# Start-up phase rework: weight loads, weight transposes, weight-maximum reduction and the prologue's instruction order

A Trainium2 kernel in raw Bass, reviewed for correctness before it was run.

## The reference

~~~python
import numpy as np
import jax
import jax.numpy as jnp
def _softmax(x, axis=-1):
    return jax.nn.softmax(x, axis=axis)
def _gelu(x):
    return jax.nn.gelu(x, approximate=True)
def _silu(x):
    return jax.nn.silu(x)
def _sigmoid(x):
    return jax.nn.sigmoid(x)
def _layernorm(x, axis=-1, eps=1e-05):
    m = jnp.mean(x, axis=axis, keepdims=True)
    v = jnp.var(x, axis=axis, keepdims=True)
    return (x - m) / jnp.sqrt(v + eps)
def _scatter_add(tgt, idx, src, axis=0):
    return tgt.at[idx].add(src)
def _segment_sum(src, seg, n):
    return jax.ops.segment_sum(src, seg, n)
kernel_name = 'mk_adj_preln_d1_adj_r2_e262c9'
def setup_inputs(seed: int=0):
    np.random.seed(seed)
    _w = jnp.asarray
    def _rec_inputs():
        import jax
        import jax.numpy as jnp
        _gk = jax.random.key(seed)
        x = -0.0002422 + 1 * jax.random.normal(jax.random.fold_in(_gk, 1), (64, 128, 512), jnp.float32)
        _w = (1.0 + jnp.arange(128, dtype=jnp.float32)) ** (-0.5)
        _w = _w / _w.mean()
        _pij = jnp.clip(0.03125 * _w[:, None] * _w[None, :], 0.0, 1.0)
        _a = jax.random.uniform(jax.random.fold_in(_gk, 2), (64, 128, 128)) < _pij
        adj = _a.astype(jnp.int32)
        return (x, adj)
    x, adj = _rec_inputs()
    def _L0_gnn_setup():
        import jax, jax.numpy as jnp
        import numpy as np
        IN_DIM = 512
        OUT_DIM = 512
        BATCH = 128
        NUM_OBJS = 100
        key = jax.random.key(seed)
        k1, k2, k3, k4, k5 = jax.random.split(key, 5)
        stdv = 1.0 / np.sqrt(OUT_DIM)
        feature = jax.random.normal(k1, (BATCH, NUM_OBJS, IN_DIM), dtype=jnp.float32)
        graph = jax.random.randint(k2, (BATCH, NUM_OBJS, NUM_OBJS), 0, 2, dtype=jnp.int32)
        weight = jax.random.uniform(k3, (IN_DIM, OUT_DIM), dtype=jnp.float32, minval=-stdv, maxval=stdv)
        wq = jax.random.uniform(k4, (IN_DIM, OUT_DIM), dtype=jnp.float32, minval=-stdv, maxval=stdv)
        wk = jax.random.uniform(k5, (IN_DIM, OUT_DIM), dtype=jnp.float32, minval=-stdv, maxval=stdv)
        return {'feature': feature, 'graph': graph, 'weight': weight, 'wq': wq, 'wk': wk}
    _L0_gnn_all = _L0_gnn_setup()
    _L0_gnn_in = {k: v for k, v in _L0_gnn_all.items() if k in ('weight', 'wq', 'wk')}
    del _L0_gnn_all
    return {'x': x, 'adj': adj, 'L0_gnn_weight': _L0_gnn_in['weight'], 'L0_gnn_wq': _L0_gnn_in['wq'], 'L0_gnn_wk': _L0_gnn_in['wk']}
def reference(x, adj, L0_gnn_weight, L0_gnn_wq, L0_gnn_wk):
    import jax
    import jax.numpy as jnp
    def _L0_gnn_ref(feature, graph, weight, wq, wk):
        import jax, jax.numpy as jnp
        import numpy as np
        IN_DIM = 512
        OUT_DIM = 512
        BATCH = 128
        NUM_OBJS = 100
        output = jnp.einsum('bni,io->bno', feature, weight)
        q = jnp.einsum('bni,io->bno', feature, wq)
        k = jnp.einsum('bni,io->bno', feature, wk)
        alpha = jnp.einsum('bno,bmo->bnm', q, k)
        alpha = jnp.maximum(alpha, 0.0) * (graph != 0).astype(alpha.dtype)
        alpha = jax.nn.softmax(alpha, axis=1)
        return jnp.einsum('bnm,bmo->bno', alpha, output)
    h = jnp.maximum(_layernorm(x, axis=-1), 0.0)
    x = x + _L0_gnn_ref(h, adj, L0_gnn_weight, L0_gnn_wq, L0_gnn_wk)
    return x
_drawn_inputs = setup_inputs
def setup_inputs(seed=0):
    import zlib
    import numpy as np
    out = dict(_drawn_inputs(seed))
    spreads = {}
    factors = {}
    for name, (base, spread) in spreads.items():
        noise = np.random.default_rng([zlib.crc32(name.encode()), seed]).standard_normal(out[name].shape)
        drawn = base * np.exp(spread * noise) if base else spread * noise
        out[name] = jnp.asarray(drawn.astype(out[name].dtype))
    for name, factor in factors.items():
        out[name] = (out[name] * factor).astype(out[name].dtype)
    return out
~~~

## The kernel before

This version passed the check below.

~~~python
import concourse.bass as bass
from concourse import mybir
from contextlib import ExitStack
def graph_attention_kernel(nc, x, adj, weight, wq, wk, out):
    F32, F16, BF16, I32 = mybir.dt.float32, mybir.dt.float16, mybir.dt.bfloat16, mybir.dt.int32
    ALU = mybir.AluOpType
    ACT = mybir.ActivationFunctionType
    AX = mybir.AxisListType
    B, N, D = x.shape
    K = D // N
    GB = 4
    G = B // GB
    UNROLL = 4
    TURNS = (G - 2) // UNROLL
    REST = range(1 + TURNS * UNROLL, G)
    LAST = G - 1
    SCALE_STEPS = 7
    EPS = 1e-5
    MASKED = -2.0 ** 127
    P_SCALE = 2.0 ** 14
    EXP_MASK = 0x7F800000
    INV_BITS = float(0x7F000000)
    assert N == 128 and D == 512 and B % GB == 0 and TURNS > 1 and len(REST) >= 2
    def later(g):
        return not (isinstance(g, int) and g == 0)
    def use_m(k):
        return k
    def use_v(g, b):
        return (8 + 12 * g if later(g) else K) + b
    def use_t(g, c):
        return (12 * g if later(g) else 2 * K) + c
    def use_out(g, b):
        return 12 * g + b + (12 if isinstance(g, int) and g == LAST else 16)
    def hi_v(g, b):
        return (8 + 8 * g if later(g) else K) + b
    def hi_t(g, c):
        return (4 + 8 * g if later(g) else 2 * K) + c
    x_dram = x.rearrange("b n d -> n b d")
    adj_dram = adj.rearrange("b n m -> n b m")
    out_dram = out.rearrange("b n d -> n b d")
    ctx = ExitStack()
    with ctx:
        def sb(name, shape, dt):
            return ctx.enter_context(nc.sbuf_tensor(name, shape, dt))
        def pb(name, shape, dt):
            return ctx.enter_context(nc.psum_tensor(name, shape, dt))
        def sem(name):
            return ctx.enter_context(nc.semaphore(name))
        x_sb = sb("x_sb", [N, UNROLL, GB, D], F32)
        adj_sb = sb("adj_sb", [N, 2, GB, N], I32)
        mask = sb("mask", [N, 2, GB, N], BF16)
        h = sb("h", [N, GB, D], F32)
        hT_hi = sb("hT_hi", [N, 2, K, GB, N], F16)
        hT_lo = sb("hT_lo", [N, 2, K, GB, N], F16)
        tT_hi = sb("tT_hi", [N, K, GB, N], F16)
        tT_lo = sb("tT_lo", [N, K, GB, N], F16)
        v_hi = sb("v_hi", [N, GB, D], F16)
        v_lo = sb("v_lo", [N, GB, D], F16)
        w_sb = sb("w_sb", [N, K, D], F32)
        wq_sb = sb("wq_sb", [N, K, D], F32)
        wk_sb = sb("wk_sb", [N, K, D], F32)
        wqT = sb("wqT", [N, K, D], F32)
        wkT = sb("wkT", [N, K, D], F32)
        w_hi = sb("w_hi", [N, K, D], F16)
        w_lo = sb("w_lo", [N, K, D], F16)
        m_hi = sb("m_hi", [N, K, D], F16)
        m_lo = sb("m_lo", [N, K, D], F16)
        ident = sb("ident", [N, N], F32)
        ident_bf = sb("ident_bf", [N, N], BF16)
        w_max = sb("w_max", [N, 3], F32)
        w_top = sb("w_top", [N, 3], F32)
        w_top2 = sb("w_top2", [N, 3], F32)
        pow2 = sb("pow2", [N, 3], F32)
        ipow2 = sb("ipow2", [N, 3], F32)
        w_scale = sb("w_scale", [N, 1], F32)
        m_scale = sb("m_scale", [N, 1], F32)
        s_unscale = sb("s_unscale", [N, 1], F32)
        out_unscale = sb("out_unscale", [N, 1], F32)
        raw_stats = sb("raw_stats", [N, GB, 6], F32)
        mean_var = sb("mean_var", [N, GB, 2], F32)
        eps = sb("eps", [N, GB], F32)
        minus_one = sb("minus_one", [N, GB], F32)
        minus_half = sb("minus_half", [N, GB], F32)
        var_eps = sb("var_eps", [N, GB], F32)
        neg_mean = sb("neg_mean", [N, GB], F32)
        rstd = sb("rstd", [N, GB], F32)
        shift = sb("shift", [N, GB], F32)
        row_max = sb("row_max", [N, GB], F32)
        row_top = sb("row_top", [N, GB], F32)
        below_max = sb("below_max", [N, GB, N], F32)
        exps = sb("exps", [N, GB, N], F32)
        row_sum = sb("row_sum", [N, GB], F32)
        row_sum_s = sb("row_sum_s", [N, GB], F32)
        row_inv = sb("row_inv", [N, GB], F32)
        probs = sb("probs", [N, GB, N], F32)
        p_hi = sb("p_hi", [N, GB, N], F16)
        p_lo = sb("p_lo", [N, GB, N], F16)
        bank = [pb(f"bank{k}", [N, D], F32) for k in range(4)]
        t_bank = [pb(f"t_bank{k}", [N, K, N], F32) for k in range(2)]
        s_bank = pb("s_bank", [N, GB, N], F32)
        start_bank = [t_bank[0], t_bank[1], s_bank, pb("spare_bank", [N, K, N], F32)]
        x_loaded = [sem(f"x_loaded{s}") for s in range(UNROLL)]
        adj_loaded = [sem(f"adj_loaded{s}") for s in range(2)]
        stored = [sem(f"stored{s}") for s in range(UNROLL)]
        w_loaded = sem("w_loaded")
        wq_loaded = [sem(f"wq_loaded{r}") for r in range(K)]
        wk_loaded = sem("wk_loaded")
        ident_zeroed = sem("ident_zeroed")
        consts_made = sem("consts_made")
        ident_made = sem("ident_made")
        ident_bf_made = sem("ident_bf_made")
        w_maxed = sem("w_maxed")
        w_reduced = sem("w_reduced")
        scale_step = sem("scale_step")
        w_hi_made = sem("w_hi_made")
        w_split = sem("w_split")
        wT_filled = sem("wT_filled")
        wT_copied_act = sem("wT_copied_act")
        wT_copied_vec = sem("wT_copied_vec")
        filled = sem("filled")
        hi_made = sem("hi_made")
        emptied = sem("emptied")
        stats_taken = sem("stats_taken")
        meanvar_made = sem("meanvar_made")
        ln_step = sem("ln_step")
        rstd_made = sem("rstd_made")
        h_made = sem("h_made")
        hT_filled = sem("hT_filled")
        hT_hi_made = sem("hT_hi_made")
        hT_emptied = sem("hT_emptied")
        mask_made = sem("mask_made")
        scores_filled = sem("scores_filled")
        max_found = sem("max_found")
        max_clamped = sem("max_clamped")
        scores_read = sem("scores_read")
        exp_made = sem("exp_made")
        sum_made = sem("sum_made")
        sum_scaled = sem("sum_scaled")
        inv_made = sem("inv_made")
        probs_made = sem("probs_made")
        p_split = sem("p_split")
        block = ctx.enter_context(nc.Block())
        @block.sync
        def _(sp):
            def load_x(g, s):
                sp.dma_start(x_sb[:, s], x_dram[:, bass.ds(g * GB, GB), :]).then_inc(x_loaded[s], 16)
            def load_adj(g, s):
                sp.dma_start(adj_sb[:, s], adj_dram[:, bass.ds(g * GB, GB), :]).then_inc(adj_loaded[s], 16)
            def group(i, j, more_x=True, more_adj=True):
                g = i * UNROLL + j
                if more_x:
                    sp.wait_ge(stored[(j - 1) % UNROLL], (i + (j > 0)) * (16 * GB))
                    load_x(g + UNROLL - 1, (j - 1) % UNROLL)
                if more_adj:
                    sp.wait_ge(mask_made, g + 1)
                    load_adj(g + 2, j % 2)
                for b in range(GB):
                    sp.wait_ge(emptied, use_out(g, b) + 1)
                    sp.dma_start(out_dram[:, bass.ds(g * GB + b, 1), :], x_sb[:, j, b:b + 1]).then_inc(stored[j], 16)
            for r in range(K):
                sp.dma_start(wq_sb[:, r], wq[r * N:(r + 1) * N, :]).then_inc(wq_loaded[r], 16)
            load_x(0, 0)
            load_adj(0, 0)
            load_x(1, 1)
            load_adj(1, 1)
            load_x(2, 2)
            load_x(3, 3)
            group(0, 0, more_x=False)
            with sp.Fori(0, TURNS) as i:
                for j in range(1, UNROLL + 1):
                    group(i + j // UNROLL, j % UNROLL)
            for g in REST:
                group(g // UNROLL, g % UNROLL, more_x=False, more_adj=g + 2 < G)
            for s in range(UNROLL):
                sp.wait_ge(stored[s], 16 * B // UNROLL)
        @block.gpsimd
        def _(pool):
            nc.gpsimd.memset(ident[:], 0.0).then_inc(ident_zeroed, 1)
            nc.gpsimd.memset(ident_bf[:], 0.0).then_inc(ident_zeroed, 1)
            nc.gpsimd.memset(eps[:], EPS).then_inc(consts_made, 1)
            nc.gpsimd.memset(minus_one[:], -1.0).then_inc(consts_made, 1)
            nc.gpsimd.memset(minus_half[:], -0.5).then_inc(consts_made, 1)
            pool.wait_ge(ident_zeroed, 2)
            for t, s in ((ident, ident_made), (ident_bf, ident_bf_made)):
                nc.gpsimd.affine_select(out=t[:], in_=t[:], compare_op=ALU.not_equal, fill=1.0, base=0,
                                        pattern=[[-1, N]], channel_multiplier=1).then_inc(s, 1)
            def layernorm_scales(g):
                pool.wait_ge(meanvar_made, GB * g + GB)
                if later(g):
                    pool.wait_ge(h_made, GB * g)
                nc.gpsimd.tensor_tensor(var_eps[:], mean_var[:, :, 1], eps[:], ALU.add).then_inc(ln_step, 1)
                nc.gpsimd.tensor_tensor(neg_mean[:], mean_var[:, :, 0], minus_one[:], ALU.mult).then_inc(ln_step, 1)
                pool.wait_ge(ln_step, 3 * g + 2)
                nc.gpsimd.tensor_tensor(rstd[:], var_eps[:], minus_half[:], ALU.pow).then_inc(ln_step, 1)
                pool.wait_ge(ln_step, 3 * g + 3)
                nc.gpsimd.tensor_tensor(shift[:], neg_mean[:], rstd[:], ALU.mult).then_inc(rstd_made, 1)
            def normalise(g):
                inv = row_inv[:].unsqueeze(2).to_broadcast([N, GB, N])
                pool.wait_ge(inv_made, g + 1)
                nc.gpsimd.tensor_tensor(probs[:], exps[:], inv, ALU.mult).then_inc(probs_made, 1)
                if later(g):
                    pool.wait_ge(filled, use_out(g - 1, GB - 1) + 1)
                nc.gpsimd.tensor_tensor(p_hi[:], exps[:], inv, ALU.mult).then_inc(probs_made, 1)
                pool.wait_ge(probs_made, 2 * g + 2)
                nc.gpsimd.tensor_tensor(p_lo[:], probs[:], p_hi[:], ALU.subtract).then_inc(p_split, 1)
            pool.wait_ge(consts_made, 3)
            layernorm_scales(0)
            pool.wait_ge(w_maxed, 3)
            nc.gpsimd.partition_all_reduce(w_top[:], w_max[:], N, bass.bass_isa.ReduceOp.max).then_inc(w_reduced, 1)
            layernorm_scales(1)
            layernorm_scales(2)
            normalise(0)
            with pool.Fori(0, TURNS) as i:
                for j in range(1, UNROLL + 1):
                    normalise(i * UNROLL + j)
                    layernorm_scales(i * UNROLL + j + 2)
            for g in REST:
                normalise(g)
                if g + 2 < G:
                    layernorm_scales(g + 2)
        @block.scalar
        def _(act):
            act.dma_start(wk_sb[:], wk.rearrange("(k p) d -> p k d", p=N)).then_inc(wk_loaded, 16)
            act.dma_start(w_sb[:], weight.rearrange("(k p) d -> p k d", p=N)).then_inc(w_loaded, 16)
            def normalise_h(g, s, b):
                act.wait_ge(rstd_made, g + 1)
                if later(g):
                    act.wait_ge(hT_filled, GB * (g - 1) + b + 1)
                nc.scalar.activation(h[:, b], x_sb[:, s, b], ACT.Relu, bias=shift[:, b:b + 1],
                                     scale=rstd[:, b:b + 1]).then_inc(h_made, 1)
            def hi_of_hT(g, j, b):
                act.wait_ge(hT_filled, GB * g + b + 1)
                nc.scalar.activation(hT_hi[:, j % 2, :, b, :], t_bank[b % 2][:], ACT.Copy).then_inc(hT_hi_made, 1)
            def hi_of_v(g, b):
                act.wait_ge(filled, use_v(g, b) + 1)
                nc.scalar.activation(v_hi[:, b], bank[b][:], ACT.Copy).then_inc(hi_made, 1)
            def hi_of_t(g, c):
                act.wait_ge(filled, use_t(g, c) + 1)
                nc.scalar.activation(tT_hi[:, c], bank[c][:].rearrange("p (b n) -> p b n", b=GB),
                                     ACT.Copy).then_inc(hi_made, 1)
            def exponentials(g):
                act.wait_ge(scores_read, g + 1)
                if later(g):
                    act.wait_ge(p_split, g)
                nc.scalar.activation(exps[:], below_max[:], ACT.Exp, scale=s_unscale[:]).then_inc(exp_made, 1)
            def group(i, j, nxt=True, nxt2=True):
                g = i * UNROLL + j
                s2 = (j + 2) % UNROLL
                exponentials(g)
                for b in range(GB):
                    hi_of_v(g, b)
                    if nxt2 and b == 2:
                        normalise_h(g + 2, s2, 0)
                        normalise_h(g + 2, s2, 1)
                if nxt2:
                    normalise_h(g + 2, s2, 2)
                    normalise_h(g + 2, s2, 3)
                for c in range(K):
                    if nxt:
                        hi_of_t(g + 1, c)
                    if nxt2:
                        hi_of_hT(g + 2, j, c)
            for k in range(K):
                act.wait_ge(wT_filled, k + 1)
                nc.scalar.activation(wqT[:, k], bank[k][:], ACT.Copy).then_inc(wT_copied_act, 1)
            for b in range(GB):
                normalise_h(0, 0, b)
            for b in range(2):
                hi_of_hT(0, 0, b)
            act.wait_ge(scale_step, SCALE_STEPS)
            nc.scalar.activation(w_hi[:], w_sb[:], ACT.Copy, scale=w_scale[:]).then_inc(w_hi_made, 1)
            for k in range(K):
                act.wait_ge(filled, use_m(k) + 1)
                nc.scalar.activation(m_hi[:, k], bank[k][:], ACT.Copy, scale=m_scale[:]).then_inc(hi_made, 1)
                if k < 2:
                    hi_of_hT(0, 0, k + 2)
            for b in range(2):
                hi_of_v(0, b)
            for b in range(2):
                normalise_h(1, 1, b)
                hi_of_v(0, b + 2)
            for b in range(2, GB):
                normalise_h(1, 1, b)
            for c in range(K):
                hi_of_t(0, c)
                hi_of_hT(1, 1, c)
            exponentials(0)
            normalise_h(2, 2, 0)
            normalise_h(2, 2, 1)
            for c in range(K):
                hi_of_t(1, c)
                hi_of_hT(2, 0, c)
                if c < 2:
                    normalise_h(2, 2, c + 2)
            with act.Fori(0, TURNS) as i:
                for j in range(1, UNROLL + 1):
                    group(i + j // UNROLL, j % UNROLL)
            for g in REST:
                group(g // UNROLL, g % UNROLL, nxt=g + 1 < G, nxt2=g + 2 < G)
        @block.vector
        def _(vec):
            def stats(g, s, loads, b):
                if b == 0:
                    vec.wait_ge(x_loaded[s], 16 * loads)
                    if later(g):
                        vec.wait_ge(rstd_made, g)
                nc.vector.bn_stats(raw_stats[:, b], x_sb[:, s, b]).then_inc(stats_taken, 1)
            def mean_variance(g, b):
                nc.vector.bn_aggr(mean_var[:, b], raw_stats[:, b]).then_inc(meanvar_made, 1)
            def lo_of_hT(g, j, b):
                vec.wait_ge(hT_hi_made, GB * g + b + 1)
                nc.vector.tensor_tensor(hT_lo[:, j % 2, :, b, :], t_bank[b % 2][:], hT_hi[:, j % 2, :, b, :],
                                        ALU.subtract).then_inc(hT_emptied, 1)
            def lo_of_v(g, b):
                vec.wait_ge(hi_made, hi_v(g, b) + 1)
                nc.vector.tensor_tensor(v_lo[:, b], bank[b][:], v_hi[:, b], ALU.subtract).then_inc(emptied, 1)
            def lo_of_t(g, c):
                vec.wait_ge(hi_made, hi_t(g, c) + 1)
                nc.vector.tensor_tensor(tT_lo[:, c], bank[c][:].rearrange("p (b n) -> p b n", b=GB), tT_hi[:, c],
                                        ALU.subtract).then_inc(emptied, 1)
            def make_mask(g, s, loads):
                vec.wait_ge(adj_loaded[s], 16 * loads)
                if not isinstance(g, int) or g > 1:
                    vec.wait_ge(scores_filled, g - 1)
                nc.vector.tensor_scalar(mask[:, s], adj_sb[:, s], 0.0, MASKED, ALU.is_equal,
                                        ALU.mult).then_inc(mask_made, 1)
            def softmax_shift(g):
                vec.wait_ge(scores_filled, g + 1)
                nc.vector.tensor_reduce(row_max[:], s_bank[:], AX.X, ALU.max).then_inc(max_found, 1)
                vec.wait_ge(max_found, g + 1)
                nc.vector.tensor_scalar(row_top[:], row_max[:], 0.0, None, ALU.max).then_inc(max_clamped, 1)
                vec.wait_ge(max_clamped, g + 1)
                nc.vector.scalar_tensor_tensor(below_max[:], s_bank[:], 0.0,
                                               row_top[:].unsqueeze(2).to_broadcast([N, GB, N]),
                                               ALU.max, ALU.subtract).then_inc(scores_read, 1)
            def softmax_sum(g):
                vec.wait_ge(exp_made, g + 1)
                nc.vector.tensor_reduce(row_sum[:], exps[:], AX.X, ALU.add).then_inc(sum_made, 1)
                vec.wait_ge(sum_made, g + 1)
                nc.vector.tensor_scalar(row_sum_s[:], row_sum[:], 1.0 / P_SCALE, None,
                                        ALU.mult).then_inc(sum_scaled, 1)
                vec.wait_ge(sum_scaled, g + 1)
                if later(g):
                    vec.wait_ge(probs_made, 2 * g)
                nc.vector.reciprocal(row_inv[:], row_sum_s[:]).then_inc(inv_made, 1)
            def residual(g, j, b):
                vec.wait_ge(filled, use_out(g, b) + 1)
                nc.vector.scalar_tensor_tensor(x_sb[:, j, b], bank[b][:], out_unscale[:], x_sb[:, j, b],
                                               ALU.mult, ALU.add).then_inc(emptied, 1)
            def group(i, j, nxt=True, nxt2=True):
                g = i * UNROLL + j
                def stats2(b):
                    stats(g + 2, (j + 2) % UNROLL, i + (j + 2) // UNROLL + 1, b)
                if nxt2:
                    stats2(0)
                    vec.wait_ge(stats_taken, GB * (g + 2) + 1)
                if nxt:
                    make_mask(g + 1, (j + 1) % 2, i * (UNROLL // 2) + (j + 1) // 2 + 1)
                if nxt2:
                    mean_variance(g + 2, 0)
                softmax_shift(g)
                if nxt2:
                    stats2(1)
                    vec.wait_ge(stats_taken, GB * (g + 2) + 2)
                lo_of_v(g, 0)
                if nxt2:
                    mean_variance(g + 2, 1)
                softmax_sum(g)
                if nxt2:
                    stats2(2)
                    stats2(3)
                    vec.wait_ge(stats_taken, GB * (g + 2) + 4)
                lo_of_v(g, 1)
                if nxt2:
                    mean_variance(g + 2, 2)
                    mean_variance(g + 2, 3)
                lo_of_v(g, 2)
                lo_of_v(g, 3)
                for c in range(K):
                    if nxt:
                        lo_of_t(g + 1, c)
                    if nxt2:
                        lo_of_hT(g + 2, j, c)
                for b in range(GB):
                    residual(g, j, b)
            def stats_all(g, s, b):
                stats(g, s, 1, b)
                vec.wait_ge(stats_taken, GB * g + b + 1)
                mean_variance(g, b)
            def weight_max(w, col):
                nc.vector.tensor_reduce(w_max[:, col:col + 1], w[:].rearrange("p k d -> p (k d)"), AX.X, ALU.max,
                                        apply_absolute_value=True).then_inc(w_maxed, 1)
            for r in range(K):
                vec.wait_ge(wq_loaded[r], 16)
            weight_max(wq_sb, 1)
            for k in range(K):
                vec.wait_ge(wT_filled, K + k + 1)
                nc.vector.tensor_copy(wkT[:, k].rearrange("p (r n) -> p r n", r=K),
                                      start_bank[k][:]).then_inc(wT_copied_vec, 1)
            for b in range(GB):
                stats_all(0, 0, b)
            vec.wait_ge(wk_loaded, 16)
            weight_max(wk_sb, 2)
            vec.wait_ge(w_loaded, 16)
            weight_max(w_sb, 0)
            for b in range(2):
                lo_of_hT(0, 0, b)
            vec.wait_ge(w_reduced, 1)
            nc.vector.tensor_scalar(w_top2[:], w_top[:], 2.0 ** -60, 2.0 ** 60, ALU.max,
                                    ALU.min).then_inc(scale_step, 1)
            vec.wait_ge(scale_step, 1)
            nc.vector.tensor_scalar(pow2[:].bitcast(I32), w_top2[:].bitcast(I32), EXP_MASK, None,
                                    ALU.bitwise_and).then_inc(scale_step, 1)
            vec.wait_ge(scale_step, 2)
            nc.vector.tensor_scalar(ipow2[:].bitcast(I32), pow2[:].bitcast(I32), -1.0, INV_BITS, ALU.mult,
                                    ALU.add).then_inc(scale_step, 1)
            vec.wait_ge(scale_step, 3)
            nc.vector.tensor_scalar(w_scale[:], ipow2[:, 0:1], 32.0, None, ALU.mult).then_inc(scale_step, 1)
            nc.vector.scalar_tensor_tensor(m_scale[:], ipow2[:, 1:2], 16.0 / D, ipow2[:, 2:3], ALU.mult,
                                           ALU.mult).then_inc(scale_step, 1)
            nc.vector.tensor_scalar(out_unscale[:], pow2[:, 0:1], 1.0 / (32.0 * P_SCALE), None,
                                    ALU.mult).then_inc(scale_step, 1)
            nc.vector.scalar_tensor_tensor(s_unscale[:], pow2[:, 1:2], D / 16.0, pow2[:, 2:3], ALU.mult,
                                           ALU.mult).then_inc(scale_step, 1)
            vec.wait_ge(scale_step, SCALE_STEPS)
            for k in range(K):
                if k == 2:
                    vec.wait_ge(w_hi_made, 1)
                    nc.vector.scalar_tensor_tensor(w_lo[:], w_sb[:], w_scale[:], w_hi[:], ALU.mult,
                                                   ALU.subtract).then_inc(w_split, 1)
                vec.wait_ge(hi_made, k + 1)
                nc.vector.scalar_tensor_tensor(m_lo[:, k], bank[k][:], m_scale[:], m_hi[:, k], ALU.mult,
                                               ALU.subtract).then_inc(emptied, 1)
                if k < 2:
                    lo_of_hT(0, 0, k + 2)
            make_mask(0, 0, 1)
            for b in range(GB):
                stats_all(1, 1, b)
            for b in range(GB):
                lo_of_v(0, b)
            for c in range(K):
                lo_of_t(0, c)
                lo_of_hT(1, 1, c)
                stats_all(2, 2, c)
            make_mask(1, 1, 1)
            softmax_shift(0)
            for c in range(K):
                lo_of_t(1, c)
                lo_of_hT(2, 0, c)
                if c == 0:
                    softmax_sum(0)
            for b in range(GB):
                residual(0, 0, b)
            with vec.Fori(0, TURNS) as i:
                for j in range(1, UNROLL + 1):
                    group(i + j // UNROLL, j % UNROLL)
            for g in REST:
                group(g // UNROLL, g % UNROLL, nxt=g + 1 < G, nxt2=g + 2 < G)
        @block.tensor
        def _(pe):
            def transpose_h(g, b, n):
                pe.wait_ge(h_made, GB * g + b + 1)
                if n is not None:
                    pe.wait_ge(hT_emptied, n - 1)
                for k in range(K):
                    last = nc.tensor.transpose(t_bank[b % 2][:, k], h[:, b, k * N:(k + 1) * N], ident[:])
                last.then_inc(hT_filled, 1)
            def product_t(g, s, c):
                pe.wait_ge(emptied, use_t(g, c) - 3)
                for k in range(K):
                    mh = m_hi[:, k, c * N:(c + 1) * N]
                    ml = m_lo[:, k, c * N:(c + 1) * N]
                    nc.tensor.matmul(bank[c][:], mh, hT_hi[:, s, k], start=k == 0, stop=False)
                    nc.tensor.matmul(bank[c][:], mh, hT_lo[:, s, k], start=False, stop=False)
                    last = nc.tensor.matmul(bank[c][:], ml, hT_hi[:, s, k], start=False, stop=k == K - 1)
                last.then_inc(filled, 1)
            def product_v(g, s, b):
                pe.wait_ge(emptied, use_v(g, b) - 3)
                for k in range(K):
                    nc.tensor.matmul(bank[b][:], hT_hi[:, s, k, b], w_hi[:, k], start=k == 0, stop=False)
                    nc.tensor.matmul(bank[b][:], hT_hi[:, s, k, b], w_lo[:, k], start=False, stop=False)
                    last = nc.tensor.matmul(bank[b][:], hT_lo[:, s, k, b], w_hi[:, k], start=False, stop=k == K - 1)
                last.then_inc(filled, 1)
            def scores(g, s):
                pe.wait_ge(emptied, use_t(g, K - 1) + 1)
                pe.wait_ge(mask_made, g + 1)
                if later(g):
                    pe.wait_ge(scores_read, g)
                for b in range(GB):
                    o = s_bank[:, b]
                    nc.tensor.matmul(o, mask[:, s, b], ident_bf[:], start=True, stop=False)
                    for k in range(K):
                        nc.tensor.matmul(o, hT_hi[:, s, k, b], tT_hi[:, k, b], start=False, stop=False)
                        nc.tensor.matmul(o, hT_hi[:, s, k, b], tT_lo[:, k, b], start=False, stop=False)
                        last = nc.tensor.matmul(o, hT_lo[:, s, k, b], tT_hi[:, k, b], start=False, stop=k == K - 1)
                last.then_inc(scores_filled, 1)
            def product_out(g, b):
                if b == 0:
                    pe.wait_ge(p_split, g + 1)
                pe.wait_ge(emptied, use_out(g, b) - 3)
                nc.tensor.matmul(bank[b][:], p_hi[:, b], v_hi[:, b], start=True, stop=False)
                nc.tensor.matmul(bank[b][:], p_hi[:, b], v_lo[:, b], start=False, stop=False)
                nc.tensor.matmul(bank[b][:], p_lo[:, b], v_hi[:, b], start=False, stop=True).then_inc(filled, 1)
            def group(i, j, nxt=True, nxt2=True):
                g = i * UNROLL + j
                scores(g, j % 2)
                for b in range(GB):
                    product_v(g, j % 2, b)
                if nxt:
                    pe.wait_ge(hT_emptied, GB * g + 2 * GB)
                for c in range(K):
                    if nxt:
                        product_t(g + 1, (j + 1) % 2, c)
                    if nxt2:
                        transpose_h(g + 2, c, GB * (g + 2) + c)
                for b in range(GB):
                    product_out(g, b)
            def product_m(c):
                for k in range(K):
                    last = nc.tensor.matmul(bank[c][:], wqT[:, k, c * N:(c + 1) * N], wkT[:, k], start=k == 0,
                                            stop=k == K - 1)
                last.then_inc(filled, 1)
            pe.wait_ge(ident_made, 1)
            for r in range(K):
                pe.wait_ge(wq_loaded[r], 16)
                for k in range(K):
                    last = nc.tensor.transpose(bank[k][:, r * N:(r + 1) * N], wq_sb[:, r, k * N:(k + 1) * N], ident[:])
                    if r == K - 1:
                        last.then_inc(wT_filled, 1)
            pe.wait_ge(wk_loaded, 16)
            for k in range(K):
                for r in range(K):
                    last = nc.tensor.transpose(start_bank[k][:, r], wk_sb[:, r, k * N:(k + 1) * N], ident[:])
                last.then_inc(wT_filled, 1)
            pe.wait_ge(wT_copied_act, K)
            pe.wait_ge(wT_copied_vec, K)
            product_m(0)
            product_m(1)
            transpose_h(0, 0, None)
            transpose_h(0, 1, None)
            product_m(2)
            transpose_h(0, 2, 2)
            transpose_h(0, 3, 3)
            product_m(3)
            pe.wait_ge(w_split, 1)
            for b in range(GB):
                pe.wait_ge(hT_emptied, b + 1)
                product_v(0, 0, b)
            for c in range(K):
                product_t(0, 0, c)
                transpose_h(1, c, GB + c)
            pe.wait_ge(ident_bf_made, 1)
            scores(0, 0)
            pe.wait_ge(hT_emptied, 2 * GB)
            for c in range(K):
                product_t(1, 1, c)
                transpose_h(2, c, 2 * GB + c)
            for b in range(GB):
                product_out(0, b)
            with pe.Fori(0, TURNS) as i:
                for j in range(1, UNROLL + 1):
                    group(i + j // UNROLL, j % UNROLL)
            for g in REST:
                group(g // UNROLL, g % UNROLL, nxt=g + 1 < G, nxt2=g + 2 < G)
_INS = ["x", "adj", "L0_gnn_weight", "L0_gnn_wq", "L0_gnn_wk"]
def kernel(**inputs):
    import numpy as _np
    import concourse.bacc as _bacc
    from concourse import mybir as _mybir
    from concourse.bass_utils import run_bass_kernel_spmd as _run
    nc = _bacc.Bacc("TRN2", target_bir_lowering=False, num_devices=1)
    arrays, args = {}, []
    for name in _INS:
        a = _np.ascontiguousarray(inputs[name])
        arrays[f"in_{name}"] = a
        args.append(nc.dram_tensor(f"in_{name}", a.shape, _mybir.dt.from_np(a.dtype), kind="ExternalInput").ap())
    shape = inputs["x"].shape
    args.append(nc.dram_tensor("out_h", shape, _mybir.dt.float32, kind="ExternalOutput").ap())
    graph_attention_kernel(nc, *args)
    r = _run(nc, [arrays], core_ids=[0])
    return r.results[0]["out_h"]
~~~

## The change

The change shortens the prologue before the steady loop. `wk` is loaded in four row blocks like `wq`, and each block's transposes fill one PSUM bank, so ScalarE and VectorE can empty a bank while the next block is still loading. The absolute maxima of `wq` and `wk` are taken per block into a `[N, 3, K]` tile, reduced over partitions in one GpSimd call, then folded to three values on VectorE. The `weight` load moves to the sync queue. The group-1 mask, the group-2 statistics and one group-2 normalisation are reordered to fill waiting time.

~~~diff
--- before.py
+++ after.py
@@ -13,9 +13,9 @@
     UNROLL = 4
     TURNS = (G - 2) // UNROLL
     REST = range(1 + TURNS * UNROLL, G)
     LAST = G - 1
-    SCALE_STEPS = 7
+    SCALE_STEPS = 8
     EPS = 1e-5
     MASKED = -2.0 ** 127
     P_SCALE = 2.0 ** 14
     EXP_MASK = 0x7F800000
@@ -58,17 +58,18 @@
         v_lo = sb("v_lo", [N, GB, D], F16)
         w_sb = sb("w_sb", [N, K, D], F32)
         wq_sb = sb("wq_sb", [N, K, D], F32)
         wk_sb = sb("wk_sb", [N, K, D], F32)
-        wqT = sb("wqT", [N, K, D], F32)
-        wkT = sb("wkT", [N, K, D], F32)
+        wqT = sb("wqT", [N, K, K, N], F32)
+        wkT = sb("wkT", [N, K, K, N], F32)
         w_hi = sb("w_hi", [N, K, D], F16)
         w_lo = sb("w_lo", [N, K, D], F16)
         m_hi = sb("m_hi", [N, K, D], F16)
         m_lo = sb("m_lo", [N, K, D], F16)
         ident = sb("ident", [N, N], F32)
         ident_bf = sb("ident_bf", [N, N], BF16)
-        w_max = sb("w_max", [N, 3], F32)
+        w_max = sb("w_max", [N, 3, K], F32)
+        w_maxs = sb("w_maxs", [N, 3, K], F32)
         w_top = sb("w_top", [N, 3], F32)
         w_top2 = sb("w_top2", [N, 3], F32)
         pow2 = sb("pow2", [N, 3], F32)
         ipow2 = sb("ipow2", [N, 3], F32)
@@ -103,9 +104,9 @@
         adj_loaded = [sem(f"adj_loaded{s}") for s in range(2)]
         stored = [sem(f"stored{s}") for s in range(UNROLL)]
         w_loaded = sem("w_loaded")
         wq_loaded = [sem(f"wq_loaded{r}") for r in range(K)]
-        wk_loaded = sem("wk_loaded")
+        wk_loaded = [sem(f"wk_loaded{r}") for r in range(K)]
         ident_zeroed = sem("ident_zeroed")
         consts_made = sem("consts_made")
         ident_made = sem("ident_made")
         ident_bf_made = sem("ident_bf_made")
@@ -159,8 +160,9 @@
                     sp.dma_start(out_dram[:, bass.ds(g * GB + b, 1), :], x_sb[:, j, b:b + 1]).then_inc(stored[j], 16)
             for r in range(K):
                 sp.dma_start(wq_sb[:, r], wq[r * N:(r + 1) * N, :]).then_inc(wq_loaded[r], 16)
             load_x(0, 0)
+            sp.dma_start(w_sb[:], weight.rearrange("(k p) d -> p k d", p=N)).then_inc(w_loaded, 16)
             load_adj(0, 0)
             load_x(1, 1)
             load_adj(1, 1)
             load_x(2, 2)
@@ -204,10 +206,11 @@
                 pool.wait_ge(probs_made, 2 * g + 2)
                 nc.gpsimd.tensor_tensor(p_lo[:], probs[:], p_hi[:], ALU.subtract).then_inc(p_split, 1)
             pool.wait_ge(consts_made, 3)
             layernorm_scales(0)
-            pool.wait_ge(w_maxed, 3)
-            nc.gpsimd.partition_all_reduce(w_top[:], w_max[:], N, bass.bass_isa.ReduceOp.max).then_inc(w_reduced, 1)
+            pool.wait_ge(w_maxed, 2 * K + 1)
+            nc.gpsimd.partition_all_reduce(w_maxs[:].rearrange("p w k -> p (w k)"),
+                                           w_max[:].rearrange("p w k -> p (w k)"), N, bass.bass_isa.ReduceOp.max).then_inc(w_reduced, 1)
             layernorm_scales(1)
             layernorm_scales(2)
             normalise(0)
             with pool.Fori(0, TURNS) as i:
@@ -219,10 +222,10 @@
                 if g + 2 < G:
                     layernorm_scales(g + 2)
         @block.scalar
         def _(act):
-            act.dma_start(wk_sb[:], wk.rearrange("(k p) d -> p k d", p=N)).then_inc(wk_loaded, 16)
-            act.dma_start(w_sb[:], weight.rearrange("(k p) d -> p k d", p=N)).then_inc(w_loaded, 16)
+            for r in range(K):
+                act.dma_start(wk_sb[:, r], wk[r * N:(r + 1) * N, :]).then_inc(wk_loaded[r], 16)
             def normalise_h(g, s, b):
                 act.wait_ge(rstd_made, g + 1)
                 if later(g):
                     act.wait_ge(hT_filled, GB * (g - 1) + b + 1)
@@ -259,11 +262,12 @@
                     if nxt:
                         hi_of_t(g + 1, c)
                     if nxt2:
                         hi_of_hT(g + 2, j, c)
-            for k in range(K):
-                act.wait_ge(wT_filled, k + 1)
-                nc.scalar.activation(wqT[:, k], bank[k][:], ACT.Copy).then_inc(wT_copied_act, 1)
+            for r in range(K):
+                act.wait_ge(wT_filled, 2 * r + 1)
+                nc.scalar.activation(wqT[:, :, r], bank[r][:].rearrange("p (k n) -> p k n", k=K),
+                                     ACT.Copy).then_inc(wT_copied_act, 1)
             for b in range(GB):
                 normalise_h(0, 0, b)
             for b in range(2):
                 hi_of_hT(0, 0, b)
@@ -283,10 +287,10 @@
                 normalise_h(1, 1, b)
             for c in range(K):
                 hi_of_t(0, c)
                 hi_of_hT(1, 1, c)
+            normalise_h(2, 2, 0)
             exponentials(0)
-            normalise_h(2, 2, 0)
             normalise_h(2, 2, 1)
             for c in range(K):
                 hi_of_t(1, c)
                 hi_of_hT(2, 0, c)
@@ -386,36 +390,35 @@
             def stats_all(g, s, b):
                 stats(g, s, 1, b)
                 vec.wait_ge(stats_taken, GB * g + b + 1)
                 mean_variance(g, b)
-            def weight_max(w, col):
-                nc.vector.tensor_reduce(w_max[:, col:col + 1], w[:].rearrange("p k d -> p (k d)"), AX.X, ALU.max,
-                                        apply_absolute_value=True).then_inc(w_maxed, 1)
+            def weight_max(w, out, axes):
+                nc.vector.tensor_reduce(out, w, axes, ALU.max, apply_absolute_value=True).then_inc(w_maxed, 1)
             for r in range(K):
                 vec.wait_ge(wq_loaded[r], 16)
-            weight_max(wq_sb, 1)
-            for k in range(K):
-                vec.wait_ge(wT_filled, K + k + 1)
-                nc.vector.tensor_copy(wkT[:, k].rearrange("p (r n) -> p r n", r=K),
-                                      start_bank[k][:]).then_inc(wT_copied_vec, 1)
+                weight_max(wq_sb[:, r], w_max[:, 1, r:r + 1], AX.X)
+                vec.wait_ge(wk_loaded[r], 16)
+                weight_max(wk_sb[:, r], w_max[:, 2, r:r + 1], AX.X)
+                vec.wait_ge(wT_filled, 2 * r + 2)
+                nc.vector.tensor_copy(wkT[:, :, r], start_bank[r][:]).then_inc(wT_copied_vec, 1)
             for b in range(GB):
                 stats_all(0, 0, b)
-            vec.wait_ge(wk_loaded, 16)
-            weight_max(wk_sb, 2)
             vec.wait_ge(w_loaded, 16)
-            weight_max(w_sb, 0)
+            weight_max(w_sb[:], w_max[:, 0], AX.X)
             for b in range(2):
                 lo_of_hT(0, 0, b)
             vec.wait_ge(w_reduced, 1)
+            nc.vector.tensor_reduce(w_top[:], w_maxs[:], AX.X, ALU.max).then_inc(scale_step, 1)
+            vec.wait_ge(scale_step, 1)
             nc.vector.tensor_scalar(w_top2[:], w_top[:], 2.0 ** -60, 2.0 ** 60, ALU.max,
                                     ALU.min).then_inc(scale_step, 1)
-            vec.wait_ge(scale_step, 1)
+            vec.wait_ge(scale_step, 2)
             nc.vector.tensor_scalar(pow2[:].bitcast(I32), w_top2[:].bitcast(I32), EXP_MASK, None,
                                     ALU.bitwise_and).then_inc(scale_step, 1)
-            vec.wait_ge(scale_step, 2)
+            vec.wait_ge(scale_step, 3)
             nc.vector.tensor_scalar(ipow2[:].bitcast(I32), pow2[:].bitcast(I32), -1.0, INV_BITS, ALU.mult,
                                     ALU.add).then_inc(scale_step, 1)
-            vec.wait_ge(scale_step, 3)
+            vec.wait_ge(scale_step, 4)
             nc.vector.tensor_scalar(w_scale[:], ipow2[:, 0:1], 32.0, None, ALU.mult).then_inc(scale_step, 1)
             nc.vector.scalar_tensor_tensor(m_scale[:], ipow2[:, 1:2], 16.0 / D, ipow2[:, 2:3], ALU.mult,
                                            ALU.mult).then_inc(scale_step, 1)
             nc.vector.tensor_scalar(out_unscale[:], pow2[:, 0:1], 1.0 / (32.0 * P_SCALE), None,
@@ -437,13 +440,15 @@
             for b in range(GB):
                 stats_all(1, 1, b)
             for b in range(GB):
                 lo_of_v(0, b)
+            make_mask(1, 1, 1)
             for c in range(K):
                 lo_of_t(0, c)
                 lo_of_hT(1, 1, c)
-                stats_all(2, 2, c)
-            make_mask(1, 1, 1)
+                if c > 0:
+                    stats_all(2, 2, c - 1)
+            stats_all(2, 2, K - 1)
             softmax_shift(0)
             for c in range(K):
                 lo_of_t(1, c)
                 lo_of_hT(2, 0, c)
@@ -516,22 +521,20 @@
                 for b in range(GB):
                     product_out(g, b)
             def product_m(c):
                 for k in range(K):
-                    last = nc.tensor.matmul(bank[c][:], wqT[:, k, c * N:(c + 1) * N], wkT[:, k], start=k == 0,
+                    last = nc.tensor.matmul(bank[c][:], wqT[:, k, c], wkT[:, k], start=k == 0,
                                             stop=k == K - 1)
                 last.then_inc(filled, 1)
             pe.wait_ge(ident_made, 1)
             for r in range(K):
                 pe.wait_ge(wq_loaded[r], 16)
                 for k in range(K):
-                    last = nc.tensor.transpose(bank[k][:, r * N:(r + 1) * N], wq_sb[:, r, k * N:(k + 1) * N], ident[:])
-                    if r == K - 1:
-                        last.then_inc(wT_filled, 1)
-            pe.wait_ge(wk_loaded, 16)
-            for k in range(K):
-                for r in range(K):
-                    last = nc.tensor.transpose(start_bank[k][:, r], wk_sb[:, r, k * N:(k + 1) * N], ident[:])
+                    last = nc.tensor.transpose(bank[r][:, k * N:(k + 1) * N], wq_sb[:, r, k * N:(k + 1) * N], ident[:])
+                last.then_inc(wT_filled, 1)
+                pe.wait_ge(wk_loaded[r], 16)
+                for k in range(K):
+                    last = nc.tensor.transpose(start_bank[r][:, k], wk_sb[:, r, k * N:(k + 1) * N], ident[:])
                 last.then_inc(wT_filled, 1)
             pe.wait_ge(wT_copied_act, K)
             pe.wait_ge(wT_copied_vec, K)
             product_m(0)
~~~

## The check

The check is the build for the chip, then a run in the instruction-level simulator with its race detector on. The run must end, and the outputs must be finite and agree with the reference within bounds. The ways it can end:

A. it passes
B. a data race: two accesses to the same memory (SBUF, PSUM or DRAM) that nothing orders, a PSUM bank conflict among them
C. a semaphore race: a wait that different increments can meet, or an increment or clear that is not ordered with a wait and can change what the wait sees
D. deadlock or hang: instructions wait on each other for ever, whether the build finds the cycle, the simulator stops, or the run times out
E. NaN or inf turns up in an output or on the way
F. wrong values: finite, but they differ from the reference by more than the check allows
G. a read of memory that was never written or still holds another tile's data, or an access out of bounds
H. the build refuses the kernel: no space, an operand or instruction that the hardware rules do not allow, or a check of the builder such as low-precision accumulation
I. the chip stops the program with an error

## The review, before the run

Constants: K = GB = 4, G = 16, TURNS = 3, REST = 13..15. The steady loop and the tail are untouched, so the question is whether the prologue still hands over the same data, buffers and semaphore counts.

**Transposed weights.** PE writes `bank[r][:, k*N:(k+1)*N]` from `wq_sb[:, r, k*N:(k+1)*N]`, so `bank[r][p, k, n] = wq[rN+n, kN+p]`. ScalarE copies this to `wqT[:, :, r]`, giving `wqT[p, k, r, n]`. That is the old tile with its last dimension split. `product_m` reads `wqT[:, k, c]` where it read columns `c*N:(c+1)*N`, which are the same elements. `wkT[:, k]` is 512 contiguous fp32 values as `[4, 128]`. `product_t` already passes a moving operand of that shape into `bank[c][:]`.

**`wT_filled`.** PE alone increments it, in the order wq block r (value 2r+1), then wk block r (2r+2). ScalarE waits `2 * r + 1` and VectorE waits `2 * r + 2`; the total is 8. Each increment sits on the last of four transposes into one bank, and matmuls complete in order. While a bank is being emptied, PE writes a different one.

**Reuse of those banks.** PE waits `wT_copied_act` and `wT_copied_vec` for K before `product_m(0)`. That covers `bank[0..3]`, both `t_bank`s, `s_bank` and the spare. Each bank receives four transposes and accumulates nothing, as before.

**Loads.** Each `wk_loaded[r]` receives one DMA of 16, and both PE and VectorE wait for it. `w_sb` is now issued from sync; VectorE waits `w_loaded`, and ScalarE's `w_hi` is ordered through `scale_step`. No wait precedes any of these loads on its queue.

**Maxima.** `w_maxed` gets 4×2 increments plus one for `w_sb`, which is 9 and matches `2 * K + 1`. All 12 columns of `w_max` are written: rows 1 and 2 column by column, row 0 by the `[N, 4, 512]` to `[N, 4]` reduction. The GpSimd reduction covers `[N, 12]`, and `w_maxs` is read after `w_reduced`. The fold to `w_top` keeps the order w, wq, wk that `pow2` and `ipow2` index. A maximum of maxima is exact, so the scales are unchanged.

**`scale_step`.** w_top 1, w_top2 2, pow2 3, ipow2 4, then four scales reach 8. The waits 1, 2, 3, 4 and `SCALE_STEPS` = 8 follow the shifted chain on both VectorE and ScalarE.

**Early mask.** `make_mask(1, 1, 1)` writes slot 1, which nobody has read, after `adj_loaded[1]`. `mask_made` still counts 1 then 2 in group order, so sync's reload of slot 1 still follows.

**Shifted statistics.** `stats_all(2, 2, c - 1)` runs for b = 0, 1, 2 and then 3, so `stats_taken` and `meanvar_made` end at 12. The b = 0 call waits `rstd_made` 2, which protects `mean_var` and `raw_stats` from group 1. GpSimd reaches that value with `meanvar_made` 8 and `h_made` 4, both already produced. The order of `emptied` and `hT_emptied` increments does not change.

**Moved normalisation.** This reordering deserves the least trust, because a wait moved ahead of `exponentials(0)` could close a cycle. `normalise_h(2, 2, 0)` needs `rstd_made` 3 and `hT_filled` 5. The first needs `meanvar_made` 12, issued by VectorE before `softmax_shift(0)`, and `h_made` 8, issued earlier by ScalarE. GpSimd runs `layernorm_scales(2)` before `normalise(0)`. The second comes from PE's group-1 transposes, before `scores(0, 0)`. None of these depends on `exponentials(0)`. The wait on 5 also protects `h[:, 0]`, and `h_made` keeps its order.

**Space and shapes.** SBUF use stays near 145 KiB per partition, PSUM stays at eight banks, and three semaphores are added. Strided writes such as `wqT[:, :, r]` have the same form as `hT_hi[:, j % 2, :, b, :]`. The only new operand size is the 12-column GpSimd reduction, a plain 2-D contiguous view.

Chances: A 93%, B 2%, C 1%, D 1%, E 0.3%, F 0.7%, G 0.5%, H 1.3%, I 0.2%.

Forecast: A

## The result

The version passed the check.

## Which parts matter

Each of these was run through the same check:

- the change without its part at lines 208 to 224 (from `pool.wait_ge(w_maxed, 3)`) of the kernel before: was refused by the build ("AssertionError: assertion failed: in_free_size == out_free_size /   line 581, in kernel: graph_attention_kernel(nc, *args) /   line 178, in graph_attention_kernel: @block.gpsimd")
- the change without its part at lines 263 to 405 (from `for k in range(K):`) of the kernel before: was refused by the build ("AssertionError: tensor_reduce output free size mismatch: expected 1 elements per partition for axis=X, but output has 4 elements. Input shape: (128, 2048), output shape: (128, 1, 4) /   line 584, in kernel: graph_attention_kernel(nc, *args) /   line 303, in graph_attention_kernel: @block.vector")
- the change without its part at lines 409 to 441 (from `nc.vector.tensor_scalar(w_top2[:], w_top[:], 2.0 ** -60, 2.0 ** 60, AL`) of the kernel before: read memory that it had not written, or went out of bounds ("RuntimeError: Attempt to read data for sbuf tensor w_top (id: 29) accessed memory that's uninitialized")

## Why

The change rewires who fills which bank and how many increments stand for a finished step. It holds because each renumbered semaphore, resized tile and moved wait was changed together with its partners.

**Transposes and their counter.** PE finishes `wq` block r in `bank[r]`, then `wk` block r in `start_bank[r]`, with one `wT_filled` increment after each. ScalarE's `act.wait_ge(wT_filled, 2 * r + 1)` and VectorE's `vec.wait_ge(wT_filled, 2 * r + 2)` match that order. With the old ScalarE wait of `k + 1`, `bank[1]` would be read at value 2, when only the block-0 transposes are known to be done (not run). While one bank is emptied, PE fills another. `pe.wait_ge(wT_copied_act, K)` and `pe.wait_ge(wT_copied_vec, K)` hold `product_m(0)` until all eight banks are copied out.

**Layout.** `wqT[:, :, r]` receives `bank[r]` viewed as k by n, so `wqT[:, k, c]` holds the elements of the old column slice `c * N:(c + 1) * N`. A swap of k and r would pass every shape test, since both are 4, and would give wrong values (not run).

**Maxima.** VectorE makes 2·4 + 1 = 9 increments of `w_maxed`, and GpSimd waits `2 * K + 1`. All twelve columns of `w_max` are then written. With the wait left at 3 and the rest kept, GpSimd could start with the four columns of row 0 unwritten (not run).

The runs with a part left out show that the resized tile, the reduction and the fold belong together:
- Without the GpSimd part, the build stopped on `in_free_size == out_free_size`: twelve columns in, three out.
- Without the part at lines 263 to 405, the old `tensor_reduce` met "output shape: (128, 1, 4)" where one element was expected.
- Without the part from line 409, nothing wrote `w_top`, and the simulator refused the read of it.

**Scale chain.** The fold to `w_top` takes `scale_step` value 1, each later wait moves up by one, and the four final scales bring it to 8, which is `SCALE_STEPS`. Had `SCALE_STEPS` stayed 7, ScalarE's wait could pass with one scale unfinished (not run).

**Moved normalisation.** On ScalarE, `normalise_h(2, 2, 0)` now stands before `exponentials(0)`. It waits for `rstd_made` 3, which needs `meanvar_made` 12 and `h_made` 8. On VectorE, `stats_all(2, 2, K - 1)`, which completes the 12, stands before `softmax_shift(0)` and `softmax_sum(0)`. On GpSimd, `layernorm_scales(2)` stands before `normalise(0)`. On PE, the transpose that gives `hT_filled` 5 stands before `scores(0, 0)`. Nothing on the path needs the exponentials. Had the last statistics been put after `softmax_sum(0)`, VectorE would stop before that call, in `lo_of_t(1, 0)`, which waits for `hi_made` from ScalarE, ScalarE would wait for the statistics in `normalise_h(2, 2, 0)`, and neither could go on (not run).

**Early mask.** Slot 1 has no earlier reader, `adj_loaded[1]` orders the load, and `mask_made` still rises in group order.

The evidence does not settle the reorderings one by one: no run isolates the moved normalisation, shifted statistics, early mask or moved `weight` load. Nothing shown measures whether the prologue became faster.

## On a chip

No chip run is shown, so the results and the time saved on silicon are open. By the Trainium skill's page "DMA: Bandwidth & Descriptors", DMAs from different issuing engines share the same 16 DMA engines, so moving the `weight` load to sync does not by itself add bandwidth. That every block of `wq` and `wk` has its own semaphore rests on the code.

## The review in hindsight

The forecast of A was right. Two steps decided it. The first was counting with numbers: `wT_filled` to 8 with waits 2r+1 and 2r+2, `w_maxed` to 9, `scale_step` to 8. The second was tracing the wait moved ahead of `exponentials(0)` back through `rstd_made`, `meanvar_made`, `h_made` and `hT_filled` to work that stands earlier in each engine's order.

The review also said that all twelve columns of `w_max` are written, and that the fold keeps the order w, wq, wk. The runs with parts left out bear on the same chain: the resized tile fails without the new reductions, and `w_top` is unwritten without the fold.

It called the moved normalisation the place of least trust. That was a fair choice, since a cycle there would not show in any shape. No run isolates it, so its safety rests on that trace and on the whole version passing. One sentence of the review is too strong: the 12-column GpSimd reduction is not the only new operand size, since VectorE's per-block maxima, the four-column `w_sb` maximum and the fold from `w_maxs` to `w_top` are new shapes too.

## What to carry to other kernels

When a step is inserted at the head of a chain of counted waits, or a tile gains a dimension, follow every later wait, the final total, every producer and every consumer; the three runs here that left some of them behind all failed. When a wait is moved ahead of other work on an in-order engine, trace everything it needs back and check that none of it depends on the work it now precedes. When a load is cut into blocks that are in flight together and waited for one by one, give each block its own semaphore: the Trainium skill's page "DMA: Bandwidth & Descriptors" says a shared count can be filled by a later DMA's early completions.
